# A change to a kernel

A Trainium2 kernel in raw Bass. Each change is traced through the code before it is run; then its result is given, and at the end why.

## The inputs

From the reference program:

~~~python
kernel_name = 'mk_xattn_ffn_d1_seqx_r4_7d3f17'
~~~

The reference program's inputs, by name, type and shape:

~~~text
x: float32 [2, 512, 1024]
ctx_4096: float32 [2, 1024, 1024]
L0_xattn_Wq: float32 [1024, 4096]
L0_xattn_Wk: float32 [1024, 1024]
L0_xattn_Wv: float32 [1024, 1024]
L0_xattn_Wo: float32 [4096, 1024]
L0_xattn_q_norm_w: float32 [128]
L0_xattn_k_norm_w: float32 [128]
L0_ffn_A: float32 [64, 16, 1024]
L0_ffn_B: float32 [64, 1024, 16]
L0_ffn_Wr: float32 [64, 1024]
~~~

## The kernel

This version passes the check below. Parts that the changes do not touch are left out, as marked.

~~~python
import concourse.bass as bass
from concourse import mybir
from contextlib import ExitStack
F32 = mybir.dt.float32
F32R = mybir.dt.float32r
ACT = mybir.ActivationFunctionType
ALU = mybir.AluOpType
AX = mybir.AxisListType
P = 128
NB = 2
SQ = 512
SC = 1024
SK = SC + SQ
D = 1024
DC = D // P
HEADS = 32
KVH = 8
DH = 128
GRP = HEADS // KVH
QT = SQ // P
KT = SK // P
CW = 512
HPC = CW // DH
LN_EPS = 1e-5
RMS_EPS = 1e-6
EXPERTS = 64
RANK = 16
KR = EXPERTS * RANK
GATE_SCALE = 32.0 / RANK
def split_matmul(nc, out, w_hi, w_lo, x_hi, x_lo, start, stop):
    nc.tensor.matmul(out, w_hi, x_hi, start=start, stop=False)
    nc.tensor.matmul(out, w_hi, x_lo, start=False, stop=False)
    return nc.tensor.matmul(out, w_lo, x_hi, start=False, stop=stop)
def projections(nc, x, ctx_t, w_kvq, q_norm, k_norm, ident, k_s, v_s, q_s):
    NKV = KVH // HPC
    NQC = HEADS // HPC
    CTX_PIECE = 256
    PIECE = DC * CTX_PIECE
    WROWS = PIECE // CW
    WP = DC // WROWS
    CP = SC // CTX_PIECE
    UNITS = 2 * NKV * KT + NQC * QT
    NORMS = NKV * KT + NQC * QT
    VUNITS = NKV * KT
    ITEMS = CP + WP * (2 * NKV + NQC)
    K_UNITS = NKV * KT
    LAST = UNITS - 1
    with ExitStack() as ctx:
        def sb(name, shape, dt=F32):
            return ctx.enter_context(nc.sbuf_tensor(name, shape, dt))
        def sem(name):
            return ctx.enter_context(nc.semaphore(name))
# ... lines 53 to 56 left out
        stage = sb("stage_a", [P, 2, PIECE])
# ... lines 58 to 68 left out
        ps_u = ctx.enter_context(nc.psum_tensor("ps_u", [P, 4, CW], F32))
        ps_t = ctx.enter_context(nc.psum_tensor("ps_t", [P, 2, CW], F32))
        ps_x = ctx.enter_context(nc.psum_tensor("ps_x", [P, 2, CW], F32))
        s_stage = [sem("a_stage0"), sem("a_stage1")]
        s_hi = sem("a_hi")
        s_lo = sem("a_lo")
# ... lines 75 to 95 left out
        s_xlo = sem("a_xlo")
# ... lines 97 to 100 left out
        W_READY = {0: 3, 1: CP + 2 * WP, 2: CP + 3 * WP, 3: CP + 4 * WP}
        C_READY = [2, 4, 5, 6]
        SHARED = 3
        def split_target(kind, ci, p):
            if kind == "w":
                rows = slice(p * WROWS, (p + 1) * WROWS)
                return w_hi[:, ci % 2, rows, :], w_lo[:, ci % 2, rows, :]
            cols = slice(p * CTX_PIECE, (p + 1) * CTX_PIECE)
            return kv_hi[:, :, cols], kv_lo[:, :, cols]
        @block.sync
        def _(sp):
            def load(item, free, src):
                sp.wait_ge(s_lo, free)
                sp.dma_start(stage[:, item % 2, :].rearrange("p (j n) -> p j n", j=src.shape[1]),
                             src).then_inc(s_stage[item % 2], 16)
# ... lines 116 to 144 left out
            def split(item, ready, done, free, hi, lo):
                raw = stage[:, item % 2, :].rearrange("p (j n) -> p j n", j=hi.shape[1])
                pool.wait_ge(s_stage[item % 2], ready)
                pool.wait_ge(s_unit, free)
                pool.sem_inc(s_carry, 1)
                nc.gpsimd.tensor_scalar(hi, raw, 1.0, 1.0, ALU.mult, ALU.mult).then_inc(s_hi, 1)
                pool.wait_ge(s_hi, done)
                nc.gpsimd.tensor_tensor(lo, raw, hi.bitcast(F32), ALU.subtract).then_inc(s_lo, 1)
# ... lines 153 to 176 left out
        def unit_plan():
            return ([("k", c, t) for c in range(NKV) for t in range(KT)]
                    + [("v", NKV + c, t) for c in range(NKV) for t in range(KT)])
        PLAN = unit_plan()
# ... lines 181 to 186 left out
            def product(u, wbuf, t, rest_ready=None):
                cols = slice(t * P, (t + 1) * P)
                for j in range(DC):
                    if rest_ready is not None and j == WROWS:
                        pe.wait_ge(s_lo, rest_ready)
                    last = split_matmul(nc, ps_u[:, u % 4, :], kv_hi[:, j, cols], kv_lo[:, j, cols],
                                        w_hi[:, wbuf, j, :], w_lo[:, wbuf, j, :], j == 0, j == DC - 1)
                last.then_inc(s_unit, 1)
            def transposes(m, ready, free):
                pe.wait_ge(s_kn, ready)
                pe.wait_ge(s_ev, free)
                for h in range(HPC):
                    last = nc.tensor.transpose(ps_t[:, m % 2, h * P:(h + 1) * P], kn[:, m % 2, h * P:(h + 1) * P],
                                               ident[:, :])
                last.then_inc(s_tr, 1)
# ... lines 202 to 258 left out
            def square(u, m, ready):
                act.wait_ge(s_unit, ready)
                nc.scalar.activation(sq[:, m % 2, :], ps_u[:, u % 4, :], ACT.Square).then_inc(s_sq, 1)
            def root(m, ready):
                act.wait_ge(s_var, ready)
                nc.scalar.activation(ss[:, m % 2, 1, :], ss[:, m % 2, 0, :], ACT.Sqrt).then_inc(s_sqrt, 1)
            def copy_out(m, ready, stored, weight):
                act.wait_ge(s_tr, ready)
                act.wait_ge(s_st[m % 2], stored)
                nc.scalar.activation(ev[:, m % 2, :], ps_t[:, m % 2, :], ACT.Copy, scale=weight).then_inc(s_ev, 1)
            def store(m, ready, dst):
                act.wait_ge(s_ev, ready)
                act.dma_start(dst, ev[:, m % 2, :].rearrange("d (h t) -> d h t", h=HPC)).then_inc(s_st[m % 2], 16)
# ... lines 272 to 304 left out
                    def out_block(r):
                        m = K_UNITS + r
                        copy_out(m, b * NORMS + j * (2 * QT) + (NORMS + m + 1),
                                 b * (8 * NORMS) + j * (16 * QT) + 16 * (m // 2 + 1), wqs[:, 0:1])
                        store(m, b * NORMS + j * (2 * QT) + (NORMS + m + 1),
                              q_s[bass.ds(j * (2 * HPC) + (r // QT) * HPC, HPC), bass.ds(b, 1), :,
                                  (r % QT) * P:(r % QT + 1) * P].rearrange("h o d t -> d (h o) t"))
# ... lines 312 to 327 left out
        def _(dve):
# ... lines 329 to 353 left out
            DV = 2 * NORMS + 4 * QT
# ... lines 355 to 390 left out
def attention(nc, k_s, v_s, q_s, wo, x, acc, ident):
    BLK = QT * (SK // CW)
    NBLK = SK // CW
    BODY = NB * GRP * BLK
    HB = NB * GRP
    TILES = HB * QT
    LAG_E, LAG_T, LAG_V = 3, BLK + 2, BLK + 4
    LAG_RB = BLK + 6
    LAG_O = LAG_V + BLK - 1
    RB = 4
    N_WO = QT * (D // CW)
    with ExitStack() as ctx:
        def sb(name, shape, dt=F32):
            return ctx.enter_context(nc.sbuf_tensor(name, shape, dt))
        def sem(name):
            return ctx.enter_context(nc.semaphore(name))
# ... lines 407 to 414 left out
        stage = sb("stage_b", [P, 2, SK])
# ... lines 416 to 418 left out
        o_hi = sb("o_hi", [P, GRP, SQ], F32R)
        o_lo = sb("o_lo", [P, GRP, SQ], F32R)
# ... lines 421 to 426 left out
        ps_s = ctx.enter_context(nc.psum_tensor("ps_s", [P, RB, CW], F32))
        ps_p = ctx.enter_context(nc.psum_tensor("ps_p", [P, 2, CW], F32))
        ps_o = ctx.enter_context(nc.psum_tensor("ps_o", [P, SQ], F32))
        ps_m = ctx.enter_context(nc.psum_tensor("ps_m", [P, CW], F32))
# ... lines 431 to 433 left out
        s_hi = sem("b_hi")
        s_lo = sem("b_lo")
# ... lines 436 to 447 left out
        s_o = sem("b_o")
# ... lines 449 to 451 left out
        s_add = sem("b_add")
        block = ctx.enter_context(nc.Block())
        ITEMS = [("k", 0), ("q", 0), ("q", 1), ("v", 0), ("k", 1), ("q", 2), ("v", 1), ("q", 3),
                 ("w", 0), ("w", 1), ("w", 2), ("w", 3), ("q", 4), ("q", 5), ("q", 6), ("q", 7)]
        NI = len(ITEMS)
        DONE = {it: i + 1 for i, it in enumerate(ITEMS)}
        assert NI % 2 == 0
        WO_SLOTS = {LAG_V + GRP * BLK + 4 + u + d: (b, u)
                    for b, d in ((0, 0), (1, GRP * BLK - BODY)) for u in range(N_WO)}
        WO_FIRST = [s for s, (b, u) in WO_SLOTS.items() if u == 0]
        WO_ALL = NB * N_WO
        SHARED = 3
        def split_operands(i):
            kind, n = ITEMS[i]
            if kind == "k":
                return k_hi[:, n, :], k_lo[:, n, :], stage[:, i % 2, :]
            if kind == "v":
                return (v_hi[:, n, :, :].rearrange("p t d -> p (t d)"), v_lo[:, n, :, :].rearrange("p t d -> p (t d)"),
                        stage[:, i % 2, :])
            if kind == "q":
                return q_hi[:, n % 2, :], q_lo[:, n % 2, :], stage[:, i % 2, 0:SQ]
            return wo_hi[:, n, :], wo_lo[:, n, :], stage[:, i % 2, 0:D]
        @block.sync
        def _(sp):
            with sp.Fori(0, KVH) as g:
                for i, (kind, n) in enumerate(ITEMS):
                    sp.wait_ge(s_lo, g * NI + (NI + i - 1))
                    if kind == "k":
                        dst, src = stage[:, i % 2, :], k_s[bass.ds(g, 1), n, :, :].rearrange("o d t -> d (o t)")
# ... lines 481 to 486 left out
                    else:
                        dst, src = stage[:, i % 2, 0:D], wo[bass.ds(g * (GRP * DH) + n * DH, DH), :]
                    sp.dma_start(dst, src).then_inc(s_stage[i % 2], 16)
        @block.gpsimd
        def _(pool):
            pool.sem_inc(s_lo, NI)
            def run(g):
                for i, (kind, n) in enumerate(ITEMS):
                    if isinstance(g, int) and i < SHARED:
                        continue
                    pool.wait_ge(s_stage[i % 2], g * (8 * NI) + 16 * (i // 2 + 1))
                    if kind == "k":
                        pool.wait_ge(s_score, g * BODY + (n + 1) * GRP * BLK)
                    elif kind == "v":
                        pool.wait_ge(s_pv, g * BODY + (n + 1) * GRP * BLK)
                    elif kind == "q":
                        pool.wait_ge(s_score, g * BODY + (BODY + (n - 1) * BLK))
                    else:
                        pool.wait_ge(s_wo, g * (NB * N_WO) + NB * N_WO)
                    hi, lo, raw = split_operands(i)
                    pool.sem_inc(s_carry, 1)
                    nc.gpsimd.tensor_scalar(hi, raw, 1.0, 1.0, ALU.mult, ALU.mult).then_inc(s_hi, 1)
                    pool.wait_ge(s_hi, g * NI + i + 1)
                    nc.gpsimd.tensor_tensor(lo, raw, hi.bitcast(F32), ALU.subtract).then_inc(s_lo, 1)
            pool.wait_ge(s_lo, NI + SHARED)
            run(0)
            with pool.Fori(1, KVH) as g:
                run(g)
        def exists(k, s):
            return not (isinstance(k, int) and (k == 0 and s < 0 or k == KVH and s >= 0))
        def wo_exists(k, s):
            return not (isinstance(k, int) and (k == 0 and WO_SLOTS[s][0] == 1 or k == KVH and WO_SLOTS[s][0] == 0))
        def slots(k):
            return range(BODY if not (isinstance(k, int) and k == KVH) else 2 * BLK + 8)
        @block.tensor
        def _(pe):
            pe.sem_inc(s_score, BODY)
            pe.sem_inc(s_pv, BODY)
            pe.sem_inc(s_wo, NB * N_WO)
            pe.sem_inc(s_tr, BODY)
            def run(k):
                for s in slots(k):
                    if exists(k, s):
                        n, i, c = s // BLK, (s % BLK) // NBLK, s % NBLK
                        if s % (GRP * BLK) == 0:
                            pe.wait_ge(s_lo, k * NI + (NI + DONE["k", n // GRP]))
                        if s % BLK == 0:
                            pe.wait_ge(s_lo, k * NI + (NI + DONE["q", n]))
                        pe.wait_ge(s_exp, k * BODY + (BODY + s - RB + 1))
                        qs, ks, b = slice(i * P, (i + 1) * P), slice(c * CW, (c + 1) * CW), n // GRP
# ... lines 537 to 539 left out
                    if exists(k, y):
                        n, j = y // BLK % HB, y % BLK
                        if y % (GRP * BLK) == 0:
                            pe.wait_ge(s_lo, k * NI + (NI + DONE["v", n // GRP]))
                        if j == 0:
                            pe.wait_ge(s_o, k * HB + (HB + y // BLK))
                        pe.wait_ge(s_plo, k * BODY + (BODY + y + 1))
                        split_matmul(nc, ps_o[:, :], v_hi[:, n // GRP, j, :], v_lo[:, n // GRP, j, :],
                                     pt_hi[:, j % 2, :], pt_lo[:, j % 2, :], j == 0, j == BLK - 1).then_inc(s_pv, 1)
                    y = s - LAG_T
                    if exists(k, y):
# ... lines 551 to 554 left out
                        for i in range(QT):
                            last = nc.tensor.transpose(ps_p[:, j % 2, i * P:(i + 1) * P],
                                                       pr[:, n % 2, i, j * P:(j + 1) * P], ident[:, :])
                        last.then_inc(s_tr, 1)
                    y = s - LAG_RB
                    if y % BLK == 0 and exists(k, y):
                        n = y // BLK % HB
                        before = -N_WO if s < WO_FIRST[1] else 0 if s < WO_FIRST[0] else N_WO
                        pe.wait_ge(s_ri, k * HB + (y // BLK + 1))
                        pe.wait_ge(s_on, k * HB + (HB + y // BLK))
                        pe.wait_ge(s_add, k * WO_ALL + (WO_ALL + before))
                        for i in range(QT):
                            last = nc.tensor.transpose(ps_m[:, i * P:(i + 1) * P],
                                                       ri[:, n % 2, i:i + 1].to_broadcast([P, P]), ident[:, :])
                        last.then_inc(s_rb, 1)
                    if s in WO_SLOTS and wo_exists(k, s):
                        b, u = WO_SLOTS[s]
                        before = u - b * N_WO
                        if u == 0:
                            y = (s - LAG_RB) // BLK
                            if not exists(k, y):
                                y = -1
                            pe.wait_ge(s_on, k * HB + (HB + y + 1))
                            pe.wait_ge(s_olo, k * HB + (HB + (GRP if b == 0 else 0)))
                            if b == 0:
                                pe.wait_ge(s_lo, k * NI + (NI + DONE["w", GRP - 1]))
                        else:
                            pe.wait_ge(s_add, k * WO_ALL + (WO_ALL + before))
                        qs, ws = slice(u // 2 * P, (u // 2 + 1) * P), slice(u % 2 * CW, (u % 2 + 1) * CW)
                        for h in range(GRP):
                            last = split_matmul(nc, ps_m[:, :], o_hi[:, h, qs], o_lo[:, h, qs],
                                                wo_hi[:, h, ws], wo_lo[:, h, ws], h == 0, h == GRP - 1)
                        last.then_inc(s_wo, 1)
            run(0)
            with pe.Fori(1, KVH) as k:
                run(k)
            run(KVH)
        @block.scalar
        def _(act):
            act.sem_inc(s_exp, BODY)
            act.sem_inc(s_on, HB)
            for i in range(SHARED):
                hi, lo, raw = split_operands(i)
                act.wait_ge(s_stage[i % 2], 16 * (i // 2 + 1))
                nc.scalar.activation(hi, raw, ACT.Copy).then_inc(s_hi, 1)
            def run(k):
                for s in slots(k):
                    if isinstance(k, int) and k == 0 and s == 2 * BLK:
                        act.dma_start(acc[:, :, :], x.rearrange("(t p) d -> p t d", p=P)).then_inc(s_acc, 16)
                    y = s - LAG_E
                    if exists(k, y):
                        n, i, c = y // BLK % HB, (y % BLK) // NBLK, y % NBLK
                        if y % BLK == 0:
                            pr_free = k * BODY + (BODY + (y // BLK - 1) * BLK)
                            act.wait_ge(s_tr, pr_free)
                        act.wait_ge(s_nm, k * TILES + (y // NBLK + 1))
                        nc.scalar.activation(pr[:, n % 2, i, c * CW:(c + 1) * CW], ps_s[:, y % RB, :], ACT.Exp,
                                             bias=nm[:, n % 2, i:i + 1],
                                             accum_out=rs[:, n % 2, i, c:c + 1]).then_inc(s_exp, 1)
                    y = s - LAG_O - 1
                    if y % BLK == 0 and exists(k, y):
                        h = y // BLK % GRP
                        if h == 0:
                            act.wait_ge(s_wo, k * WO_ALL + (WO_ALL + y // BLK // GRP * N_WO))
                        act.wait_ge(s_o, k * HB + (HB + y // BLK + 1))
                        nc.scalar.activation(o_hi[:, h, :], on[:, :], ACT.Copy).then_inc(s_ohi, 1)
                    y = s - LAG_RB - 1
                    if y % BLK == 0 and exists(k, y):
                        act.wait_ge(s_olo, k * HB + (HB + y // BLK))
                        act.wait_ge(s_rb, k * HB + (y // BLK + 1))
                        nc.scalar.activation(on[:, :], ps_m[:, :], ACT.Copy).then_inc(s_on, 1)
                    y = s - LAG_T
                    if exists(k, y):
                        j = y % BLK
                        act.wait_ge(s_pv, k * BODY + (BODY + y - 1))
                        act.wait_ge(s_tr, k * BODY + (BODY + y + 1))
                        nc.scalar.activation(pt_hi[:, j % 2, :], ps_p[:, j % 2, :], ACT.Copy).then_inc(s_phi, 1)
            run(0)
            with act.Fori(1, KVH) as k:
# ... lines 634 to 636 left out
        def _(dve):
# ... lines 638 to 641 left out
            for i in range(SHARED):
                hi, lo, raw = split_operands(i)
                dve.wait_ge(s_hi, i + 1)
                nc.vector.tensor_tensor(lo, raw, hi.bitcast(F32), ALU.subtract).then_inc(s_lo, 1)
            def run(k):
                for s in slots(k):
                    y = s - LAG_O
                    if y % BLK == 0 and exists(k, y):
                        dve.wait_ge(s_pv, k * BODY + (BODY + y + BLK))
                        dve.wait_ge(s_on, k * HB + (HB + y // BLK + 1))
                        nc.vector.tensor_tensor(on[:, :], ps_o[:, :], on[:, :], ALU.mult).then_inc(s_o, 1)
                    if exists(k, s):
                        n, i, c = s // BLK, (s % BLK) // NBLK, s % NBLK
                        dve.wait_ge(s_score, k * BODY + (BODY + s + 1))
                        nc.vector.reduce_max(mx[:, n % 2, i, c:c + 1], ps_s[:, s % RB, :], AX.X).then_inc(s_max, 1)
                        if c == NBLK - 1:
                            dve.wait_ge(s_max, k * BODY + s + 1)
                            nc.vector.tensor_reduce(nm[:, n % 2, i:i + 1], mx[:, n % 2, i, :], AX.X, ALU.max,
                                                    negate=True).then_inc(s_nm, 1)
                    y = s - LAG_T
                    if exists(k, y):
                        j = y % BLK
                        dve.wait_ge(s_phi, k * BODY + (y + 1))
                        nc.vector.tensor_tensor(pt_lo[:, j % 2, :], ps_p[:, j % 2, :], pt_hi[:, j % 2, :].bitcast(F32),
                                                ALU.subtract).then_inc(s_plo, 1)
                    y = s - LAG_RB + 2
                    if y % BLK == 0 and exists(k, y):
                        n = y // BLK % HB
                        dve.wait_ge(s_exp, k * BODY + (BODY + y + BLK))
                        nc.vector.tensor_reduce(rt[:, n % 2, :], rs[:, n % 2, :, :], AX.X, ALU.add).then_inc(s_rt, 1)
                    y = s - LAG_RB + 1
                    if y % BLK == 0 and exists(k, y):
                        n = y // BLK % HB
                        dve.wait_ge(s_rt, k * HB + (y // BLK + 1))
                        nc.vector.reciprocal(ri[:, n % 2, :], rt[:, n % 2, :]).then_inc(s_ri, 1)
                    y = s - LAG_O - 2
                    if y % BLK == 0 and exists(k, y):
                        h = y // BLK % GRP
                        dve.wait_ge(s_ohi, k * HB + (y // BLK + 1))
                        nc.vector.tensor_tensor(o_lo[:, h, :], on[:, :], o_hi[:, h, :].bitcast(F32),
                                                ALU.subtract).then_inc(s_olo, 1)
                    if s in WO_SLOTS and wo_exists(k, s):
                        b, u = WO_SLOTS[s]
                        if isinstance(k, int) and k == 0 and u == 0:
                            dve.wait_ge(s_acc, 16)
                        dve.wait_ge(s_wo, k * WO_ALL + (WO_ALL + u - b * N_WO + 1))
                        part = acc[:, b * QT + u // 2, u % 2 * CW:(u % 2 + 1) * CW]
                        nc.vector.tensor_tensor(part, part, ps_m[:, :], ALU.add).then_inc(s_add, 1)
            run(0)
            with dve.Fori(1, KVH) as k:
                run(k)
            run(KVH)
def experts(nc, a_t, b_r, wr_t, acc, ident, out):
    TOP = 8
    TAKEN = -3.0e38
    MC = KR // P
    RC = P // EXPERTS
    NE = D // CW
    NV = QT * NE
    with ExitStack() as ctx:
        def sb(name, shape, dt=F32):
            return ctx.enter_context(nc.sbuf_tensor(name, shape, dt))
        def sem(name):
            return ctx.enter_context(nc.semaphore(name))
        y_hi = sb("y_hi", [P, DC, SQ], F32R)
        y_lo = sb("y_lo", [P, DC, SQ], F32R)
        h_hi = sb("h_hi", [P, MC, SQ], F32R)
        h_lo = sb("h_lo", [P, MC, SQ], F32R)
        b_hi = sb("b_hi", [P, MC, D], F32R)
        b_lo = sb("b_lo", [P, MC, D], F32R)
        a_hi = sb("a_hi", [P, 2, DC, P], F32R)
        a_lo = sb("a_lo", [P, 2, DC, P], F32R)
        wr_hi = sb("wr_hi", [P, DC, EXPERTS], F32R)
        wr_lo = sb("wr_lo", [P, DC, EXPERTS], F32R)
        stage = sb("stage_c", [P, 2, D])
        yn = sb("yn", [P, 2, D])
        gx = sb("gx", [P, SQ])
        hg = sb("hg", [P, 2, SQ])
        gates = sb("gates", [P, QT, P])
        ln_st = sb("ln_st_c", [P, NE, 6])
        ln_mv = sb("ln_mv_c", [P, 2])
        ln_r = sb("ln_r_c", [P, 2])
        sc = sb("sc", [P, EXPERTS])
        sc2 = sb("sc2", [P, EXPERTS])
        z = sb("z", [P, 2, EXPERTS])
        best = sb("best", [P, 2, TOP])
        row = sb("row", [P, 3])
        ps_x = ctx.enter_context(nc.psum_tensor("ps_xc", [P, NE, CW], F32))
        ps_h = ctx.enter_context(nc.psum_tensor("ps_h", [P, 2, SQ], F32))
        ps_y = ctx.enter_context(nc.psum_tensor("ps_y", [P, 2, CW], F32))
        ps_g = ctx.enter_context(nc.psum_tensor("ps_g", [P, SQ], F32))
        ps_r = ctx.enter_context(nc.psum_tensor("ps_r", [P, EXPERTS], F32))
        s_stage = [sem("c_stage0"), sem("c_stage1")]
        s_hi = sem("c_hi")
        s_bhi = sem("c_bhi")
        s_lo = sem("c_lo")
        s_dv = sem("c_dv")
        s_var = sem("c_var")
        s_root = sem("c_root")
        s_yn = sem("c_yn")
        s_xtr = sem("c_xtr")
        s_xhi = sem("c_xhi")
        s_xlo = sem("c_xlo")
        s_r = sem("c_r")
        s_sc = sem("c_sc")
        s_rmax = sem("c_rmax")
        s_e = sem("c_e")
        s_gate = sem("c_gate")
        s_h = sem("c_h")
        s_g = sem("c_g")
        s_gx = sem("c_gx")
        s_hg = sem("c_hg")
        s_hhi = sem("c_hhi")
        s_hlo = sem("c_hlo")
# ... lines 756 to 759 left out
        ITEMS = [("r", 0, 0), ("a", 0, 0)]
        for m in range(MC):
            if m + 1 < MC:
                ITEMS.append(("a", 0, m + 1))
            ITEMS.append(("b", 0, m))
        ITEMS += [("a", 1, m) for m in range(MC)]
        AT = {it: i for i, it in enumerate(ITEMS)}
        def landed(eng, i):
            eng.wait_ge(s_stage[i % 2], 16 * (i // 2 + 1))
        LN_STEPS = ["n0", "n1", "t0", "n2", "t1", "n3", "t2", "t3", "r0", "r1", "r2", "r3"]
        STEPS = [(s[0], 0, int(s[1])) for s in LN_STEPS]
        STEPS += [("h", 0, m) for m in range(MC + 1)]
        between = [["n0"], ["n1", "t0"], ["n2", "t1"], ["n3", "t2"], ["t3", "r0"], ["r1"], ["r2"], ["r3"]]
        for v in range(NV):
            STEPS += [("y", 0, v)] + [(s[0], 1, int(s[1])) for s in between[v]]
        STEPS += [("h", 1, m) for m in range(MC + 1)] + [("y", 1, v) for v in range(NV)]
        @block.sync
        def _(sp):
            a_view = a_t.rearrange("(j p) n -> p j n", p=P)
            for i, (kind, b, m) in enumerate(ITEMS):
                if i >= 2:
                    sp.wait_ge(s_lo, i - 1)
                if kind == "r":
                    dst = stage[:, i % 2, 0:DC * EXPERTS].rearrange("p (j n) -> p j n", j=DC)
                    src = wr_t.rearrange("(j p) n -> p j n", p=P)
                elif kind == "a":
                    dst = stage[:, i % 2, :].rearrange("p (j n) -> p j n", j=DC)
                    src = a_view[:, :, m * P:(m + 1) * P]
                else:
                    dst, src = stage[:, i % 2, :], b_r[m * P:(m + 1) * P, :]
                sp.dma_start(dst, src).then_inc(s_stage[i % 2], 16)
        @block.gpsimd
        def _(pool):
            n_hi = 0
            for i, (kind, b, m) in enumerate(ITEMS):
                raw = stage[:, i % 2, :]
                if kind == "b":
                    pool.wait_ge(s_bhi, m + 1)
                    nc.gpsimd.tensor_tensor(b_lo[:, m, :], raw, b_hi[:, m, :].bitcast(F32), ALU.subtract)\
                        .then_inc(s_lo, 1)
                    continue
                landed(pool, i)
                if kind == "r":
                    hi, lo, raw = wr_hi[:, :, :], wr_lo[:, :, :], stage[:, i % 2, 0:DC * EXPERTS]
                else:
                    hi, lo = a_hi[:, m % 2, :, :], a_lo[:, m % 2, :, :]
                    if b * MC + m >= 2:
                        pool.wait_ge(s_h, b * MC + m - 1)
                hi, lo = hi.rearrange("p j n -> p (j n)"), lo.rearrange("p j n -> p (j n)")
                nc.gpsimd.tensor_scalar(hi, raw, 1.0, 1.0, ALU.mult, ALU.mult).then_inc(s_hi, 1)
                n_hi += 1
                pool.wait_ge(s_hi, n_hi)
                nc.gpsimd.tensor_tensor(lo, raw, hi.bitcast(F32), ALU.subtract).then_inc(s_lo, 1)
        @block.tensor
        def _(pe):
            for kind, b, n in STEPS:
                if kind == "t":
                    t = b * QT + n
                    pe.wait_ge(s_yn, t + 1)
                    for e in range(NE):
                        if t:
                            pe.wait_ge(s_xlo, NE * (t - 1) + e + 1)
                        for j in range(HPC):
                            c = e * HPC + j
                            last = nc.tensor.transpose(ps_x[:, e, j * P:(j + 1) * P],
                                                       yn[:, t % 2, c * P:(c + 1) * P], ident[:, :])
                        last.then_inc(s_xtr, 1)
                elif kind == "r":
                    t = b * QT + n
                    if t == 0:
                        pe.wait_ge(s_lo, AT["r", 0, 0] + 1)
                    else:
                        pe.wait_ge(s_sc, t)
                    pe.wait_ge(s_xlo, NE * (t + 1))
                    cols = slice(n * P, (n + 1) * P)
                    for j in range(DC):
                        last = split_matmul(nc, ps_r[:, :], y_hi[:, j, cols], y_lo[:, j, cols],
                                            wr_hi[:, j, :], wr_lo[:, j, :], j == 0, j == DC - 1)
                    last.then_inc(s_r, 1)
                elif kind == "h":
                    if n < MC:
                        q = b * MC + n
                        pe.wait_ge(s_lo, AT["a", b, n] + 1)
                        if q >= 2:
                            pe.wait_ge(s_hg, q - 1)
                        for j in range(DC):
                            last = split_matmul(nc, ps_h[:, n % 2, :], a_hi[:, n % 2, j, :], a_lo[:, n % 2, j, :],
                                                y_hi[:, j, :], y_lo[:, j, :], j == 0, j == DC - 1)
                        last.then_inc(s_h, 1)
                    if n == 0:
                        pe.wait_ge(s_gate, RC * QT * (b + 1))
                        if b:
                            pe.wait_ge(s_gx, b)
                        for i in range(QT):
                            last = nc.tensor.transpose(ps_g[:, i * P:(i + 1) * P], gates[:, i, :], ident[:, :])
                        last.then_inc(s_g, 1)
                elif kind == "y":
                    q = b * NV + n
                    i, e = n // NE, n % NE
                    if n == 0:
                        pe.wait_ge(s_hlo, MC * (b + 1))
                        if b == 0:
                            pe.wait_ge(s_lo, AT["b", 0, MC - 1] + 1)
                    if q >= 2:
                        pe.wait_ge(s_ot, q - 1)
                    rows, cols = slice(i * P, (i + 1) * P), slice(e * CW, (e + 1) * CW)
                    for m in range(MC):
                        last = split_matmul(nc, ps_y[:, n % 2, :], h_hi[:, m, rows], h_lo[:, m, rows],
                                            b_hi[:, m, cols], b_lo[:, m, cols], m == 0, m == MC - 1)
                    last.then_inc(s_y, 1)
        @block.scalar
        def _(act):
            for kind, b, n in STEPS:
                t = b * QT + n
# ... lines 874 to 876 left out
                elif kind == "t":
                    if b == 1 and n == 0:
                        act.wait_ge(s_h, MC)
                    for e in range(NE):
                        act.wait_ge(s_xtr, NE * t + e + 1)
                        nc.scalar.activation(y_hi[:, e * HPC:(e + 1) * HPC, n * P:(n + 1) * P],
                                             ps_x[:, e, :].rearrange("p (j t) -> p j t", j=HPC), ACT.Copy)\
                            .then_inc(s_xhi, 1)
                elif kind == "r":
                    act.wait_ge(s_rmax, t + 1)
                    nc.scalar.activation(z[:, 1, :], sc[:, :], ACT.Exp, bias=row[:, 0:1]).then_inc(s_e, 1)
                elif kind == "h":
                    if n > 0:
                        m = n - 1
                        q = b * MC + m
                        if m == 0:
                            act.wait_ge(s_g, b + 1)
                            if b:
                                act.wait_ge(s_hg, MC)
                            nc.scalar.activation(gx[:, :], ps_g[:, :], ACT.Copy).then_inc(s_gx, 1)
                        if b == 1 and m == 0:
                            act.wait_ge(s_y, NV)
                        act.wait_ge(s_hg, q + 1)
                        nc.scalar.activation(h_hi[:, m, :], hg[:, m % 2, :], ACT.Copy).then_inc(s_hhi, 1)
                        if b == 0:
                            landed(act, AT["b", 0, m])
                            nc.scalar.activation(b_hi[:, m, :], stage[:, AT["b", 0, m] % 2, :], ACT.Copy)\
                                .then_inc(s_bhi, 1)
                elif kind == "y":
                    q = b * NV + n
                    act.wait_ge(s_ot, q + 1)
                    act.dma_start(out[(b * QT + n // NE) * P:(b * QT + n // NE + 1) * P,
                                      n % NE * CW:(n % NE + 1) * CW],
                                  acc[:, b * QT + n // NE, n % NE * CW:(n % NE + 1) * CW]).then_inc(s_out, 16)
            act.wait_ge(s_out, 16 * NB * NV)
        @block.vector
        def _(dve):
            links = [0]
            def link(ins):
                links[0] += 1
                ins.then_inc(s_dv, 1)
                dve.wait_ge(s_dv, links[0])
            for kind, b, n in STEPS:
                t = b * QT + n
                if kind == "n":
# ... lines 922 to 925 left out
                    link(nc.vector.bn_aggr(ln_mv[:, :], ln_st[:, :, :]))
                    nc.vector.tensor_scalar(ln_mv[:, 1:2], ln_mv[:, 1:2], LN_EPS, None, ALU.add).then_inc(s_var, 1)
                    dve.wait_ge(s_root, t + 1)
                    link(nc.vector.reciprocal(ln_r[:, 1:2], ln_r[:, 0:1]))
                    if t >= 2:
                        dve.wait_ge(s_xtr, NE * (t - 1))
                    nc.vector.tensor_scalar(yn[:, t % 2, :], acc[:, t, :], ln_mv[:, 0:1], ln_r[:, 1:2],
                                            ALU.subtract, ALU.mult).then_inc(s_yn, 1)
                    dve.wait_ge(s_yn, t + 1)
                elif kind == "t":
                    for e in range(NE):
                        dve.wait_ge(s_xhi, NE * t + e + 1)
                        rows, cols = slice(e * HPC, (e + 1) * HPC), slice(n * P, (n + 1) * P)
                        nc.vector.tensor_tensor(y_lo[:, rows, cols], ps_x[:, e, :].rearrange("p (j t) -> p j t", j=HPC),
                                                y_hi[:, rows, cols].bitcast(F32), ALU.subtract).then_inc(s_xlo, 1)
                elif kind == "r":
                    dve.wait_ge(s_r, t + 1)
                    nc.vector.tensor_copy(sc[:, :], ps_r[:, :]).then_inc(s_sc, 1)
                    dve.wait_ge(s_sc, t + 1)
                    link(nc.vector.max(best[:, 0, :], sc[:, :]))
                    nc.vector.tensor_scalar(row[:, 0:1], best[:, 0, 0:1], -1.0, None, ALU.mult).then_inc(s_rmax, 1)
                    link(nc.vector.match_replace(z[:, 0, :], best[:, 0, :], sc[:, :], TAKEN))
                    link(nc.vector.max(best[:, 1, :], z[:, 0, :]))
                    link(nc.vector.match_replace(sc2[:, :], best[:, 1, :], z[:, 0, :], TAKEN))
                    link(nc.vector.tensor_scalar(z[:, 0, :], sc2[:, :], TAKEN, None, ALU.is_equal))
                    dve.wait_ge(s_e, t + 1)
                    link(nc.vector.tensor_tensor(z[:, 1, :], z[:, 1, :], z[:, 0, :], ALU.mult))
                    link(nc.vector.reduce_sum(row[:, 1:2], z[:, 1, :], AX.X))
                    link(nc.vector.reciprocal(row[:, 2:3], row[:, 1:2]))
                    if b == 1 and n == 0:
                        dve.wait_ge(s_g, 1)
                    for r in range(RC):
                        nc.vector.tensor_scalar(gates[:, n, r * EXPERTS:(r + 1) * EXPERTS], z[:, 1, :], row[:, 2:3],
                                                GATE_SCALE, ALU.mult, ALU.mult).then_inc(s_gate, 1)
                    dve.wait_ge(s_gate, RC * (t + 1))
                elif kind == "h":
                    if n > 0:
                        m = n - 1
                        q = b * MC + m
                        dve.wait_ge(s_h, q + 1)
                        dve.wait_ge(s_gx, b + 1)
                        if q >= 2:
                            dve.wait_ge(s_hlo, q - 1)
                        nc.vector.tensor_tensor(hg[:, m % 2, :], ps_h[:, m % 2, :], gx[:, :], ALU.mult)\
                            .then_inc(s_hg, 1)
                        dve.wait_ge(s_hhi, q + 1)
                        nc.vector.tensor_tensor(h_lo[:, m, :], hg[:, m % 2, :], h_hi[:, m, :].bitcast(F32),
                                                ALU.subtract).then_inc(s_hlo, 1)
                elif kind == "y":
                    q = b * NV + n
                    dve.wait_ge(s_y, q + 1)
                    part = acc[:, b * QT + n // NE, n % NE * CW:(n % NE + 1) * CW]
                    nc.vector.tensor_tensor(part, part, ps_y[:, n % 2, :], ALU.add).then_inc(s_ot, 1)
def cross_attention_and_experts(nc, x, ctx_t, w_kvq, q_norm, k_norm, wo, a_t, b_r, wr_t, out):
    x_rows = x.rearrange("b s d -> (b s) d")
    out_rows = out.rearrange("b s d -> (b s) d")
    k_s = nc.dram_tensor("k_s", (KVH, NB, P, SK), F32, kind="Internal").ap()
    v_s = nc.dram_tensor("v_s", (KVH, NB, P, KT, DH), F32, kind="Internal").ap()
    q_s = nc.dram_tensor("q_s", (HEADS, NB, P, SQ), F32, kind="Internal").ap()
    with nc.sbuf_tensor("ident", [P, P], F32) as ident:
        projections(nc, x_rows, ctx_t, w_kvq, q_norm, k_norm, ident, k_s, v_s, q_s)
        with nc.sbuf_tensor("acc", [P, NB * QT, D], F32) as acc:
            attention(nc, k_s, v_s, q_s, wo, x_rows, acc, ident)
            experts(nc, a_t, b_r, wr_t, acc, ident, out_rows)
def kernel(**inputs):
# ... lines 991 to 1006 left out
    ins = [nc.dram_tensor(n, a.shape, F32, kind="ExternalInput").ap() for n, a in arrays.items()]
    out = nc.dram_tensor("out_0", (NB, SQ, D), F32, kind="ExternalOutput").ap()
# ... lines 1009 to 1012 left out
~~~

## The check

Each version is built for the chip and then run in the instruction-level simulator with its race detector on. The run must end, and the outputs must be finite and agree with the reference within bounds. A version can fail by a data race, a semaphore race, a deadlock, NaN or inf, wrong values, a read of memory that it has not written, or a refusal by the build. The simulator fills memory that was never written with NaN and refuses most reads of bytes that still belong to an earlier tile.

## Change 1, to the kernel above

~~~diff
--- before.py
+++ after.py
@@ -516,6 +516,10 @@
             return not (isinstance(k, int) and (k == 0 and s < 0 or k == KVH and s >= 0))
         def wo_exists(k, s):
             return not (isinstance(k, int) and (k == 0 and WO_SLOTS[s][0] == 1 or k == KVH and WO_SLOTS[s][0] == 0))
+        def last_units(k):
+            return isinstance(k, int) and k == KVH
+        def wo_bank(k, u):
+            return ps_o[:, :] if last_units(k) and u % 2 else ps_m[:, :]
         def slots(k):
             return range(BODY if not (isinstance(k, int) and k == KVH) else 2 * BLK + 8)
         @block.tensor
@@ -578,11 +582,13 @@
                             pe.wait_ge(s_olo, k * HB + (HB + (GRP if b == 0 else 0)))
                             if b == 0:
                                 pe.wait_ge(s_lo, k * NI + (NI + DONE["w", GRP - 1]))
+                        elif last_units(k) and u == 1:
+                            pe.wait_ge(s_o, k * HB + HB)
                         else:
-                            pe.wait_ge(s_add, k * WO_ALL + (WO_ALL + before))
+                            pe.wait_ge(s_add, k * WO_ALL + (WO_ALL + before - (1 if last_units(k) else 0)))
                         qs, ws = slice(u // 2 * P, (u // 2 + 1) * P), slice(u % 2 * CW, (u % 2 + 1) * CW)
                         for h in range(GRP):
-                            last = split_matmul(nc, ps_m[:, :], o_hi[:, h, qs], o_lo[:, h, qs],
+                            last = split_matmul(nc, wo_bank(k, u), o_hi[:, h, qs], o_lo[:, h, qs],
                                                 wo_hi[:, h, ws], wo_lo[:, h, ws], h == 0, h == GRP - 1)
                         last.then_inc(s_wo, 1)
             run(0)
@@ -686,7 +692,7 @@
                             dve.wait_ge(s_acc, 16)
                         dve.wait_ge(s_wo, k * WO_ALL + (WO_ALL + u - b * N_WO + 1))
                         part = acc[:, b * QT + u // 2, u % 2 * CW:(u % 2 + 1) * CW]
-                        nc.vector.tensor_tensor(part, part, ps_m[:, :], ALU.add).then_inc(s_add, 1)
+                        nc.vector.tensor_tensor(part, part, wo_bank(k, u), ALU.add).then_inc(s_add, 1)
             run(0)
             with dve.Fori(1, KVH) as k:
                 run(k)
@@ -721,20 +727,19 @@
         ln_st = sb("ln_st_c", [P, NE, 6])
         ln_mv = sb("ln_mv_c", [P, 2])
         ln_r = sb("ln_r_c", [P, 2])
-        sc = sb("sc", [P, EXPERTS])
-        sc2 = sb("sc2", [P, EXPERTS])
-        z = sb("z", [P, 2, EXPERTS])
-        best = sb("best", [P, 2, TOP])
-        row = sb("row", [P, 3])
+        z = sb("z", [P, 2, QT, EXPERTS])
+        best = sb("best", [P, QT, 2, TOP])
+        row = sb("row", [P, 4, QT])
         ps_x = ctx.enter_context(nc.psum_tensor("ps_xc", [P, NE, CW], F32))
         ps_h = ctx.enter_context(nc.psum_tensor("ps_h", [P, 2, SQ], F32))
         ps_y = ctx.enter_context(nc.psum_tensor("ps_y", [P, 2, CW], F32))
         ps_g = ctx.enter_context(nc.psum_tensor("ps_g", [P, SQ], F32))
-        ps_r = ctx.enter_context(nc.psum_tensor("ps_r", [P, EXPERTS], F32))
+        ps_r = ctx.enter_context(nc.psum_tensor("ps_r", [P, QT, EXPERTS], F32))
         s_stage = [sem("c_stage0"), sem("c_stage1")]
         s_hi = sem("c_hi")
         s_bhi = sem("c_bhi")
         s_lo = sem("c_lo")
+        s_blo = sem("c_blo")
         s_dv = sem("c_dv")
         s_var = sem("c_var")
         s_root = sem("c_root")
@@ -744,6 +749,7 @@
         s_xlo = sem("c_xlo")
         s_r = sem("c_r")
         s_sc = sem("c_sc")
+        s_rtr = sem("c_rtr")
         s_rmax = sem("c_rmax")
         s_e = sem("c_e")
         s_gate = sem("c_gate")
@@ -764,12 +770,16 @@
             ITEMS.append(("b", 0, m))
         ITEMS += [("a", 1, m) for m in range(MC)]
         AT = {it: i for i, it in enumerate(ITEMS)}
+        def splits(i):
+            return sum((kind == "b") == (ITEMS[i][0] == "b") for kind, _, _ in ITEMS[:i + 1])
+        def split_sem(i):
+            return s_blo if ITEMS[i][0] == "b" else s_lo
         def landed(eng, i):
             eng.wait_ge(s_stage[i % 2], 16 * (i // 2 + 1))
-        LN_STEPS = ["n0", "n1", "t0", "n2", "t1", "n3", "t2", "t3", "r0", "r1", "r2", "r3"]
+        LN_STEPS = ["n0", "n1", "t0", "n2", "t1", "n3", "t2", "t3", "r0", "s0"]
         STEPS = [(s[0], 0, int(s[1])) for s in LN_STEPS]
         STEPS += [("h", 0, m) for m in range(MC + 1)]
-        between = [["n0"], ["n1", "t0"], ["n2", "t1"], ["n3", "t2"], ["t3", "r0"], ["r1"], ["r2"], ["r3"]]
+        between = [["n0"], ["n1", "t0"], ["n2", "t1"], ["n3", "t2"], ["t3", "r0"], ["s0"], [], []]
         for v in range(NV):
             STEPS += [("y", 0, v)] + [(s[0], 1, int(s[1])) for s in between[v]]
         STEPS += [("h", 1, m) for m in range(MC + 1)] + [("y", 1, v) for v in range(NV)]
@@ -778,7 +788,7 @@
             a_view = a_t.rearrange("(j p) n -> p j n", p=P)
             for i, (kind, b, m) in enumerate(ITEMS):
                 if i >= 2:
-                    sp.wait_ge(s_lo, i - 1)
+                    sp.wait_ge(split_sem(i - 2), splits(i - 2))
                 if kind == "r":
                     dst = stage[:, i % 2, 0:DC * EXPERTS].rearrange("p (j n) -> p j n", j=DC)
                     src = wr_t.rearrange("(j p) n -> p j n", p=P)
@@ -794,9 +804,6 @@
             for i, (kind, b, m) in enumerate(ITEMS):
                 raw = stage[:, i % 2, :]
                 if kind == "b":
-                    pool.wait_ge(s_bhi, m + 1)
-                    nc.gpsimd.tensor_tensor(b_lo[:, m, :], raw, b_hi[:, m, :].bitcast(F32), ALU.subtract)\
-                        .then_inc(s_lo, 1)
                     continue
                 landed(pool, i)
                 if kind == "r":
@@ -825,45 +832,50 @@
                                                        yn[:, t % 2, c * P:(c + 1) * P], ident[:, :])
                         last.then_inc(s_xtr, 1)
                 elif kind == "r":
-                    t = b * QT + n
-                    if t == 0:
-                        pe.wait_ge(s_lo, AT["r", 0, 0] + 1)
-                    else:
-                        pe.wait_ge(s_sc, t)
-                    pe.wait_ge(s_xlo, NE * (t + 1))
-                    cols = slice(n * P, (n + 1) * P)
+                    if b == 0:
+                        pe.wait_ge(s_lo, splits(AT["r", 0, 0]))
+                    pe.wait_ge(s_xlo, NE * QT * (b + 1))
+                    if b:
+                        pe.wait_ge(s_gx, b)
                     for j in range(DC):
-                        last = split_matmul(nc, ps_r[:, :], y_hi[:, j, cols], y_lo[:, j, cols],
-                                            wr_hi[:, j, :], wr_lo[:, j, :], j == 0, j == DC - 1)
+                        last = split_matmul(nc, ps_g[0:EXPERTS, :], wr_hi[:, j, :], wr_lo[:, j, :],
+                                            y_hi[:, j, :], y_lo[:, j, :], j == 0, j == DC - 1)
                     last.then_inc(s_r, 1)
+                elif kind == "s":
+                    pe.wait_ge(s_sc, b + 1)
+                    if b:
+                        pe.wait_ge(s_gate, RC * b)
+                    for i in range(QT):
+                        last = nc.tensor.transpose(ps_r[:, i, :], gx[0:EXPERTS, i * P:(i + 1) * P],
+                                                   ident[0:EXPERTS, 0:EXPERTS])
+                    last.then_inc(s_rtr, 1)
                 elif kind == "h":
-                    if n < MC:
-                        q = b * MC + n
-                        pe.wait_ge(s_lo, AT["a", b, n] + 1)
-                        if q >= 2:
-                            pe.wait_ge(s_hg, q - 1)
-                        for j in range(DC):
-                            last = split_matmul(nc, ps_h[:, n % 2, :], a_hi[:, n % 2, j, :], a_lo[:, n % 2, j, :],
-                                                y_hi[:, j, :], y_lo[:, j, :], j == 0, j == DC - 1)
-                        last.then_inc(s_h, 1)
-                    if n == 0:
-                        pe.wait_ge(s_gate, RC * QT * (b + 1))
-                        if b:
-                            pe.wait_ge(s_gx, b)
-                        for i in range(QT):
-                            last = nc.tensor.transpose(ps_g[:, i * P:(i + 1) * P], gates[:, i, :], ident[:, :])
-                        last.then_inc(s_g, 1)
+                    if n == MC:
+                        continue
+                    q = b * MC + n
+                    pe.wait_ge(s_lo, splits(AT["a", b, n]))
+                    if q >= 2:
+                        pe.wait_ge(s_hg, q - 1)
+                    for j in range(DC):
+                        if n == 1 and j == DC - 2:
+                            pe.wait_ge(s_gate, RC * (b + 1))
+                            for i in range(QT):
+                                last = nc.tensor.transpose(ps_g[:, i * P:(i + 1) * P], gates[:, i, :], ident[:, :])
+                            last.then_inc(s_g, 1)
+                        last = split_matmul(nc, ps_h[:, n % 2, :], a_hi[:, n % 2, j, :], a_lo[:, n % 2, j, :],
+                                            y_hi[:, j, :], y_lo[:, j, :], j == 0, j == DC - 1)
+                    last.then_inc(s_h, 1)
                 elif kind == "y":
                     q = b * NV + n
                     i, e = n // NE, n % NE
-                    if n == 0:
-                        pe.wait_ge(s_hlo, MC * (b + 1))
-                        if b == 0:
-                            pe.wait_ge(s_lo, AT["b", 0, MC - 1] + 1)
                     if q >= 2:
                         pe.wait_ge(s_ot, q - 1)
                     rows, cols = slice(i * P, (i + 1) * P), slice(e * CW, (e + 1) * CW)
                     for m in range(MC):
+                        if n == 0:
+                            pe.wait_ge(s_hlo, MC * b + m + 1)
+                            if b == 0:
+                                pe.wait_ge(s_blo, m + 1)
                         last = split_matmul(nc, ps_y[:, n % 2, :], h_hi[:, m, rows], h_lo[:, m, rows],
                                             b_hi[:, m, cols], b_lo[:, m, cols], m == 0, m == MC - 1)
                     last.then_inc(s_y, 1)
@@ -883,8 +895,15 @@
                                              ps_x[:, e, :].rearrange("p (j t) -> p j t", j=HPC), ACT.Copy)\
                             .then_inc(s_xhi, 1)
                 elif kind == "r":
-                    act.wait_ge(s_rmax, t + 1)
-                    nc.scalar.activation(z[:, 1, :], sc[:, :], ACT.Exp, bias=row[:, 0:1]).then_inc(s_e, 1)
+                    act.wait_ge(s_r, b + 1)
+                    if b:
+                        act.wait_ge(s_hg, MC * b)
+                    nc.scalar.activation(gx[0:EXPERTS, :], ps_g[0:EXPERTS, :], ACT.Copy).then_inc(s_sc, 1)
+                elif kind == "s":
+                    act.wait_ge(s_rmax, b + 1)
+                    for i in range(QT):
+                        nc.scalar.activation(z[:, 1, i, :], gates[:, i, 0:EXPERTS], ACT.Exp, bias=row[:, 0, i:i + 1])\
+                            .then_inc(s_e, 1)
                 elif kind == "h":
                     if n > 0:
                         m = n - 1
@@ -938,26 +957,35 @@
                         rows, cols = slice(e * HPC, (e + 1) * HPC), slice(n * P, (n + 1) * P)
                         nc.vector.tensor_tensor(y_lo[:, rows, cols], ps_x[:, e, :].rearrange("p (j t) -> p j t", j=HPC),
                                                 y_hi[:, rows, cols].bitcast(F32), ALU.subtract).then_inc(s_xlo, 1)
-                elif kind == "r":
-                    dve.wait_ge(s_r, t + 1)
-                    nc.vector.tensor_copy(sc[:, :], ps_r[:, :]).then_inc(s_sc, 1)
-                    dve.wait_ge(s_sc, t + 1)
-                    link(nc.vector.max(best[:, 0, :], sc[:, :]))
-                    nc.vector.tensor_scalar(row[:, 0:1], best[:, 0, 0:1], -1.0, None, ALU.mult).then_inc(s_rmax, 1)
-                    link(nc.vector.match_replace(z[:, 0, :], best[:, 0, :], sc[:, :], TAKEN))
-                    link(nc.vector.max(best[:, 1, :], z[:, 0, :]))
-                    link(nc.vector.match_replace(sc2[:, :], best[:, 1, :], z[:, 0, :], TAKEN))
-                    link(nc.vector.tensor_scalar(z[:, 0, :], sc2[:, :], TAKEN, None, ALU.is_equal))
-                    dve.wait_ge(s_e, t + 1)
-                    link(nc.vector.tensor_tensor(z[:, 1, :], z[:, 1, :], z[:, 0, :], ALU.mult))
-                    link(nc.vector.reduce_sum(row[:, 1:2], z[:, 1, :], AX.X))
-                    link(nc.vector.reciprocal(row[:, 2:3], row[:, 1:2]))
-                    if b == 1 and n == 0:
-                        dve.wait_ge(s_g, 1)
+                elif kind == "s":
+                    scores = gates[:, :, 0:EXPERTS]
+                    dve.wait_ge(s_rtr, b + 1)
+                    if b:
+                        dve.wait_ge(s_g, b)
+                    link(nc.vector.tensor_copy(scores, ps_r[:, :, :]))
+                    for i in range(QT):
+                        ins = nc.vector.max(best[:, i, 0, :], scores[:, i, :])
+                    link(ins)
+                    nc.vector.tensor_scalar(row[:, 0, :], best[:, :, 0, 0], -1.0, None, ALU.mult).then_inc(s_rmax, 1)
+                    for i in range(QT):
+                        ins = nc.vector.match_replace(z[:, 0, i, :], best[:, i, 0, :], scores[:, i, :], TAKEN)
+                    link(ins)
+                    for i in range(QT):
+                        ins = nc.vector.max(best[:, i, 1, :], z[:, 0, i, :])
+                    link(ins)
+                    dve.wait_ge(s_e, QT * (b + 1))
+                    for i in range(QT):
+                        ins = nc.vector.match_replace(scores[:, i, :], best[:, i, 1, :], z[:, 0, i, :], TAKEN)
+                    link(ins)
+                    link(nc.vector.tensor_scalar(z[:, 0, :, :], scores, TAKEN, None, ALU.is_equal))
+                    link(nc.vector.tensor_tensor(z[:, 1, :, :], z[:, 1, :, :], z[:, 0, :, :], ALU.mult))
+                    link(nc.vector.tensor_reduce(row[:, 1, :], z[:, 1, :, :], AX.X, ALU.add))
+                    link(nc.vector.reciprocal(row[:, 2, :], row[:, 1, :]))
+                    link(nc.vector.tensor_scalar(row[:, 3, :], row[:, 2, :], GATE_SCALE, None, ALU.mult))
                     for r in range(RC):
-                        nc.vector.tensor_scalar(gates[:, n, r * EXPERTS:(r + 1) * EXPERTS], z[:, 1, :], row[:, 2:3],
-                                                GATE_SCALE, ALU.mult, ALU.mult).then_inc(s_gate, 1)
-                    dve.wait_ge(s_gate, RC * (t + 1))
+                        nc.vector.tensor_tensor(gates[:, :, r * EXPERTS:(r + 1) * EXPERTS], z[:, 1, :, :],
+                                                row[:, 3, :].rearrange("p (t a) -> p t a", a=1)
+                                                .to_broadcast([P, QT, EXPERTS]), ALU.mult).then_inc(s_gate, 1)
                 elif kind == "h":
                     if n > 0:
                         m = n - 1
@@ -971,6 +999,10 @@
                         dve.wait_ge(s_hhi, q + 1)
                         nc.vector.tensor_tensor(h_lo[:, m, :], hg[:, m % 2, :], h_hi[:, m, :].bitcast(F32),
                                                 ALU.subtract).then_inc(s_hlo, 1)
+                        if b == 0:
+                            dve.wait_ge(s_bhi, m + 1)
+                            nc.vector.tensor_tensor(b_lo[:, m, :], stage[:, AT["b", 0, m] % 2, :],
+                                                    b_hi[:, m, :].bitcast(F32), ALU.subtract).then_inc(s_blo, 1)
                 elif kind == "y":
                     q = b * NV + n
                     dve.wait_ge(s_y, q + 1)
~~~

### Trace

1. Hunks in order.
- a. `wo_bank`: at k = KVH odd units use `ps_o`, even units `ps_m`.
- b. PE wo units: new `s_o` wait at u = 1, `s_add` threshold one lower at k = KVH.
- c. DVE add reads `wo_bank`.
- d. `sc`, `sc2` removed; `z`, `best`, `row`, `ps_r` gain a QT axis; new `s_blo`, `s_rtr`.
- e. `splits`, `split_sem`; steps r1 to r3 replaced by s0.
- f. SP waits on the split semaphore of item i-2; Pool skips "b".
- g. PE "r" writes `ps_g[0:64]`; "s" transposes `gx[0:64]` into `ps_r`; gate transposes move into h1 at j = 6; "y" waits per m.
- h. ACT "r" copies to `gx[0:64]`; "s" does Exp from `gates`.
- i. DVE "s" block; `b_lo` moves to DVE.

2. Attention tail (a to c). QT = 4, BLK = 12, BODY = 96, HB = 8, N_WO = 8, WO_ALL = 16, LAG_V = 16. Batch-1 slots: 16+48+4+u-48 = 20..27, inside `range(32)`. Only b = 1 exists at k = 8.
- DVE waits `s_wo >= 128+16+u-8+1 = 137+u`. With preload 16, 15 groups of 8 give 136, so unit u brings 137+u. This agrees.
- The old `s_add` wait was 136+u, meaning add u-1 done (the preload of `s_add` is left out; the formula implies 16). The new one, 135+u, means add u-2, the last reader of the same bank. u=2: 137 = add 0 (`ps_m`). u=3: 138 = add 1 (`ps_o`). u=7: 142 = add 5.
- Is `ps_o` free at u = 1? The PV wait `s_o >= k*HB + HB + y//BLK` means all heads before y are multiplied out; 64+8 = 72 covers all 64 heads. The last multiply is at DVE slot 15 (y = -12, LAG_O = 27), ahead of slot 21, so the wait is reachable. The last PV matmul has y = -1, slot 15. No PV write follows.
- Each unit opens with `h == 0` as start in its own bank. The tail closes on `pe.wait_ge(s_o, k * HB + HB)`.

3. Space. `ps_r` is 4×64×4 = 1024 bytes per partition; banks 2+2+2+1+1 = 8 as before. SBUF growth is about 1.3 KiB, not summed.

4. Items and counts. ITEMS: 0 r, 1 a0, 2 a1, 3 b0, 4 a2, 5 b1, ..., 14 a7, 15 b6, 16 b7, 17..24 a(1,m). `s_lo` is incremented by Pool only: r→1, a(0,m)→m+2, a(1,m)→10+m, equal to `splits`. `s_blo` is DVE only: b m→m+1. SP: i=3 waits `s_lo>=2` (a0, slot 1); i=5 `s_blo>=1`; i=16 `s_lo>=9`; i=17 `s_blo>=7`; i=18 `s_blo>=8`; i=19 `s_lo>=10`. Each is the last read of the slot; for "b" the ACT read precedes through `dve.wait_ge(s_bhi, m + 1)`, which also carries `landed`. One DMA per slot is in flight.

5. Cycle in the h loop, b = 0? PE h0 needs a0 only. PE h1 needs a1 (item 2, freed by r) and, at j = 6, `s_gate>=2`, given by DVE s0, which needs `s_rtr` and `s_e>=4` from steps earlier on PE and ACT. ACT h1 waits `s_g>=1`, copies `gx`, then waits `s_hg>=1`; DVE gives it after `s_h>=1`, `s_gx>=1`. ACT then copies `b_hi[0]` (item 3, issued after `s_lo>=2`); DVE writes `b_lo[0]`. Item 4 needs `s_lo>=3`, Pool's a2 needs `s_h>=1`. SP item 5 blocks until `s_blo>=1`, delaying a3 (item 6), but `b_lo[0]` does not need a3. In general `b_lo[m]` needs `s_h>=m+1`, hence a m, an earlier item. Last trip: b7 is item 16, after a7's split, which needs `s_h>=6`. a(1,0) waits `s_h>=7`, a(1,1) `s_blo>=8`; both precede y steps. No wait points forward.

6. Transposes inside the h1 group. They write `ps_g`, another bank than `ps_h[:,1]`. The Trainium skill, PSUM — Partial Sum Buffer, states that a first matmul clears written-bits only in the bank holding its output, so the partial sum keeps accumulating. `last` is reassigned before `s_h`.

7. `ps_g` lifetime. PE r(b) writes, ACT reads after `s_r>=b+1`, increments `s_sc`. PE s waits `s_sc>=b+1`, so the later gate transposes follow that read. PE r(1) waits `s_gx>=1`, ACT's full read of batch 0. All eight j start with `j == 0`, on partitions 0..63. The removed `pe.wait_ge(s_gx, b)` reappears in "r".

8. `gx` reuse. ACT r(1) waits `s_hg>=8`, the last DVE read of batch 0. Does ACT's full `gx` write in h1 overtake PE's transposes of `gx[0:64]`? It waits `s_g>=b+1`, attached to a later transpose; the same PSUM page states that matmuls complete in program order. Chain besides: `s_rtr` → DVE → `s_gate` → `s_g`. Ordered.

9. `ps_r`. Input [64 partitions, 128], output [128, 64], identity 64×64, all starting at partition 0, fp32. The printed lines show no illegal operand; the builder's own checks on a 64-row transpose or a 64-column float32r stationary are not printed. Batch-1 writes wait `s_gate>=2`, after DVE's linked copy. DVE reads after `s_rtr>=b+1`.

10. `gates` as scores. The copy waits `s_g>=b`, after PE's batch-0 reads. ACT Exp reads after `s_rmax`, which follows the linked copy and linked maxes. The overwrite by the second `match_replace` waits `s_e>=4(b+1)`. The final writes follow linked steps: is_equal read `scores` four links before. Columns 0..127 are all written (RC = 2) before `s_gate>=2(b+1)`.

11. Grouped links. Only the fourth instruction of each group carries `s_dv`. The PSUM page calls the VectorE queue strict FIFO and an attached increment a completion signal; the four instructions touch disjoint i. Whether the detector credits the earlier three is not printed; ordering by the last of an in-order engine is the reading taken. The `row[:,0]` instruction reads `best[:, :, 0]`, later writes go to `best[:, i, 1]`, after a link.

12. Removed `dve.wait_ge(s_gate, ...)`. Batch-0 gate writes read `z[:,1]` and `row[:,3]`. ACT's batch-1 Exp overwrites `z[:,1]` after `s_rmax>=2`, which follows `dve.wait_ge(s_g, 1)`, itself after PE's `s_gate>=2`. `row[:,0]` batch 1 follows `s_e>=4`. The dropped wait is covered.

13. `y_hi` readers. ACT t0 of batch 1 waits `s_h>=8`, later on PE than r(0). PE h(b,0) follows r(b), which waited `s_xlo>=8(b+1)`. In "y", n = 0 waits each `s_hlo` and `s_blo`, later n follow in program order.

14. Values. out[e, token] = wrᵀ·y; the split gives hi·hi, wr_hi·y_lo, wr_lo·y_hi, the same three terms. After transposing, `ps_r[token, i, e]`. The top-16 mask, sum over X to [P, QT], reciprocal and GATE_SCALE match the old arithmetic.

15. Weighing. No traced hunk shows an unordered access, an unreachable count or changed arithmetic. The riskiest new access is the batch-1 Exp into `z[:,1]`, closed by `dve.wait_ge(s_g, b)`; next is `ps_o` reuse, closed by the `s_o` wait. Remaining risk lies in grouped links and the 64-partition operands. A pass is expected.

Verdict before the run: it passes the check (chance of passing: 77 in 100).

### Result

The version passed the check.

## Why change 1 passed

A near version failed with a data race:

~~~text
PsumBankConflict: PSUM bank conflict (core 0): Activation READ(ps_r) and the earlier DVE READ(ps_r) both use PSUM bank 7, partitions 0-31, and nothing orders them: the earlier instruction is DVE instruction #2735 and engine Activation is only synchronized with DVE instructions through #2731.
Prior Instruction I-12648 : DVE MatchReplace out=[dt.float32@z_set+192:[[512, 128], [1, 64]]] in=[dt.float32@best_set+48:[[64, 128], [1, 8]], dt.float32@ps_r_set+192:[[256, 128], [1, 64]]] imm_value=-3e+38  update:S[c_dv]++1
[cut]
~~~

From that version to this one:

~~~diff
--- before.py
+++ after.py
@@ -903,5 +903,5 @@
                     act.wait_ge(s_rmax, b + 1)
                     for i in range(QT):
-                        nc.scalar.activation(z[:, 1, i, :], ps_r[:, i, :], ACT.Exp, bias=row[:, 0, i:i + 1])\
+                        nc.scalar.activation(z[:, 1, i, :], gates[:, i, 0:EXPERTS], ACT.Exp, bias=row[:, 0, i:i + 1])\
                             .then_inc(s_e, 1)
                 elif kind == "h":
@@ -959,23 +959,24 @@
                                                 y_hi[:, rows, cols].bitcast(F32), ALU.subtract).then_inc(s_xlo, 1)
                 elif kind == "s":
-                    second = gates[:, :, 0:EXPERTS]
+                    scores = gates[:, :, 0:EXPERTS]
                     dve.wait_ge(s_rtr, b + 1)
+                    if b:
+                        dve.wait_ge(s_g, b)
+                    link(nc.vector.tensor_copy(scores, ps_r[:, :, :]))
                     for i in range(QT):
-                        ins = nc.vector.max(best[:, i, 0, :], ps_r[:, i, :])
+                        ins = nc.vector.max(best[:, i, 0, :], scores[:, i, :])
                     link(ins)
                     nc.vector.tensor_scalar(row[:, 0, :], best[:, :, 0, 0], -1.0, None, ALU.mult).then_inc(s_rmax, 1)
                     for i in range(QT):
-                        ins = nc.vector.match_replace(z[:, 0, i, :], best[:, i, 0, :], ps_r[:, i, :], TAKEN)
+                        ins = nc.vector.match_replace(z[:, 0, i, :], best[:, i, 0, :], scores[:, i, :], TAKEN)
                     link(ins)
                     for i in range(QT):
                         ins = nc.vector.max(best[:, i, 1, :], z[:, 0, i, :])
                     link(ins)
-                    if b:
-                        dve.wait_ge(s_g, b)
+                    dve.wait_ge(s_e, QT * (b + 1))
                     for i in range(QT):
-                        ins = nc.vector.match_replace(second[:, i, :], best[:, i, 1, :], z[:, 0, i, :], TAKEN)
+                        ins = nc.vector.match_replace(scores[:, i, :], best[:, i, 1, :], z[:, 0, i, :], TAKEN)
                     link(ins)
-                    link(nc.vector.tensor_scalar(z[:, 0, :, :], second, TAKEN, None, ALU.is_equal))
-                    dve.wait_ge(s_e, QT * (b + 1))
+                    link(nc.vector.tensor_scalar(z[:, 0, :, :], scores, TAKEN, None, ALU.is_equal))
                     link(nc.vector.tensor_tensor(z[:, 1, :, :], z[:, 1, :, :], z[:, 0, :, :], ALU.mult))
                     link(nc.vector.tensor_reduce(row[:, 1, :], z[:, 1, :, :], AX.X, ALU.add))
~~~

The version holds because `ps_r` has one reader: `link(nc.vector.tensor_copy(scores, ps_r[:, :, :]))`. After that copy, VectorE's first `max` and `match_replace` groups and ScalarE's Exp all read SBUF, through `scores` or `gates[:, i, 0:EXPERTS]`.

The rule comes from the Trainium skill, PSUM — Partial Sum Buffer: two engines on one bank and quadrant at once collide, read against read included, even on disjoint columns. The message agrees.

In the near version Exp read `ps_r[:, i, :]` behind `act.wait_ge(s_rmax, b + 1)` alone, while VectorE's first `match_replace` group, issued after the `s_rmax` increment, also read `ps_r`. The message names MatchReplace I-12648 at `ps_r_set+192`, which is 3 × 64, so i = 3. DVE #2731 is likely the `s_rmax` instruction and #2735 the fourth `match_replace` behind it. All 1024 bytes per partition lie in bank 7.

The original kernel was protected the same way, by its copy into `sc`.

The copy brings one new hazard and moves an older one earlier, both closed. The second `match_replace` overwrites `scores`, so `dve.wait_ge(s_e, QT * (b + 1))` now stands before it. The copy overwrites `gates`, so `dve.wait_ge(s_g, b)`, which in the near version stood before the second `match_replace`, now stands before the copy. Dropping either was not run, and neither was a run on a chip.

The trace in hindsight. Steps 9 and 10 decided it: they place the copy, the Exp and the overwrite of `scores` in order.

The trace never asked whether two engines read the bank of `ps_r` together, so step 15 ranked `z[:,1]` and `ps_o` as riskiest and missed the place where the near version broke.

Step 2 rested on left-out lines: the `s_add` preload of 16, the `s_o` preload of 8 that its 72 implies, and the PV index y = -1 at slot 15. The pass settles, for the build and simulator only, the doubts of step 9 (64-partition operands accepted) and step 11 (grouped links credited).

To carry over. When a change removes or adds a PSUM-to-SBUF copy, list every engine that reads that PSUM bank and check that a semaphore orders each cross-engine pair, two reads included. Where the copy lands in a reused SBUF buffer, check the waits before the copy and before each overwrite.
